# A change to a kernel

A Trainium2 kernel in raw Bass. Each change is traced through the code before it is run; then its result is given, and at the end why.

## The inputs

From the reference program:

~~~python
kernel_name = 'mk_decoder_postln_d1_seqx_r4_e032c2'
~~~

The reference program's inputs, by name, type and shape:

~~~text
x: float32 [4, 1024, 256]
ctx_1024: float32 [4, 154, 256]
L0_attn_Wq: float32 [256, 256]
L0_attn_Wk: float32 [256, 256]
L0_attn_Wv: float32 [256, 256]
L0_attn_Wo: float32 [256, 256]
L0_xattn_Wq: float32 [16, 256, 16]
L0_xattn_bq: float32 [16, 16]
L0_xattn_Wk: float32 [16, 256, 16]
L0_xattn_bk: float32 [16, 16]
L0_xattn_Wv: float32 [16, 256, 16]
L0_xattn_bv: float32 [16, 16]
L0_xattn_Wo: float32 [256, 256]
L0_xattn_bo: float32 [256]
L0_ffn_w_gate: float32 [704, 256]
L0_ffn_w_up: float32 [704, 256]
L0_ffn_w_down: float32 [256, 704]
~~~

## The kernel

This version passes the check below. Parts that the changes do not touch are left out, as marked.

~~~python
import concourse.bass as bass
from concourse import mybir
from contextlib import ExitStack
FP32 = mybir.dt.float32
BF16 = mybir.dt.bfloat16
U32 = mybir.dt.uint32
ALU = mybir.AluOpType
ACT = mybir.ActivationFunctionType
X = mybir.AxisListType.X
BATCH, SEQ, HID = 4, 1024, 256
HEADS, HD = 16, 16
CTX = 154
FF = 704
WINDOW = 256
P = 128
# ... lines 16 to 21 stand in the diff
ROWS = 100
NEG = -1.0e30
EPS = 1e-5
MAGIC = 2.0 ** 22
CTXP = 160
CTX2 = CTX - P
# ... lines 28 to 32 left out
NT = BATCH * SEQ // P
ROW_LAG = 2
FILL, STEADY, DRAIN = range(3)
class Signal:
    def __init__(self, sem, per, unit=1):
        self.sem, self.per, self.unit = sem, per, unit
    def value(self, it, k):
        return it * (self.per * self.unit) + (k * self.unit + 1)
def pass_slots(rows, with_probs, with_rows):
    lag = ROW_LAG if with_probs else 0
    slots = []
    for slot in range(PAIRS + 2 if with_probs else PAIRS):
        r = slot - lag
# ... lines 46 to 51 stand in the diff
        def sb(name, shape, dt=FP32):
            return ctx.enter_context(nc.sbuf_tensor(name, shape, dt))
        def pb(name, shape, dt=FP32):
            return ctx.enter_context(nc.psum_tensor(name, shape, dt))
        owned = {"sync": [], "tensor": [], "scalar": [], "vector": [], "gpsimd": []}
        def sig(engine, name, per, unit=1):
            sem = ctx.enter_context(nc.semaphore(name))
            owned[engine].append(sem)
            return Signal(sem, per, unit)
        def scratch(name, shape, dt):
            return nc.dram_tensor(name, shape, dt, kind="Internal").ap()
        x1_d = scratch("x1_d", (BATCH * NCHUNK, CHUNK, HID), FP32)
        x2_d = scratch("x2_d", (BATCH * NCHUNK, CHUNK, HID), FP32)
        q_d = [scratch(f"q_d{c}", (2, HID, CHUNK), BF16) for c in range(NCHUNK)]
        k_d = scratch("k_d", (2, HID, WINDOW), BF16)
        kx_d = scratch("kx_d", (2, HID, CTX), BF16)
        ident = sb("ident", [P, P])
        identb = sb("identb", [P, P], BF16)
        mask_f = sb("mask_f", [P, 2, P])
        mask_q = sb("mask_q", [P, 4, P], BF16)
# ... lines 72 to 75 left out
        ones3 = sb("ones3", [3, CHUNK], BF16)
        minus1 = sb("minus1", [P, 1])
        nmean_f = [sb(f"nmean_f{i}", [P, 1]) for i in range(2)]
        pow_c = sb("pow_c", [P, TILES])
# ... lines 80 to 82 left out
        area_f = sb("area_f", [P, 24 * CHUNK])
        area_b = sb("area_b", [P, NCHUNK * PAIRS * CHUNK], BF16)
# ... lines 85 to 102 left out
        xtok = [carve(TILES, HID) for c in range(NCHUNK)]
        probs = [carve(3, CHUNK) for i in range(4)]
        o_tok = [carve(TILES, GROUPS, 4, HD) for c in range(NCHUNK)]
        res = [carve(TILES, HID) for c in range(NCHUNK)]
        carve = carver(area_b)
        q_rows = [carve(PAIRS, CHUNK) for c in range(NCHUNK)]
# ... lines 109 to 116 left out
        k_lo = sb("k_lo", [P, KT, WINDOW], BF16)
# ... lines 118 to 121 left out
        v_sb = sb("v_sb", [P, 2, HEADS, 32])
# ... lines 123 to 126 left out
        nm_hi = [sb(f"nm_hi{c}", [HEADS, CHUNK], BF16) for c in range(NCHUNK)]
        nm_lo = [sb(f"nm_lo{c}", [HEADS, CHUNK], BF16) for c in range(NCHUNK)]
        oT_raw = [sb(f"oT_raw{i}", [P, CHUNK]) for i in range(2)]
        rsum = [sb(f"rsum{i}", [P, TILES, 4, 1]) for i in range(2)]
        o_hi = sb("o_hi", [P, KT, CHUNK], BF16)
        o_lo = sb("o_lo", [P, KT, CHUNK], BF16)
        stats = sb("stats", [P, TILES, 6])
        meanvar = sb("meanvar", [P, TILES, 2])
        carry = sb("carry", [P, 1])
        var_eps = sb("var_eps", [P, TILES])
        rstd = sb("rstd", [P, TILES])
        psum = pb("psum", [P, 8, CHUNK])
        ps_t, ps_r, ps_o, ps_m = psum[:, 0:3, :], psum[:, 3:5, :], psum[:, 5, :], psum[:, 6:8, :]
# ... lines 140 to 177 left out
        w_hi_made = ctx.enter_context(nc.semaphore("w_hi_made"))
        prep_dve = ctx.enter_context(nc.semaphore("prep_dve"))
        prep_pool = ctx.enter_context(nc.semaphore("prep_pool"))
# ... lines 181 to 187 stand in the diff
                self.k_out = sig("sync", f"{ph}_k_out", 2, 16)
                self.km_in = sig("sync", f"{ph}_km_in", 6, 16)
                self.kp_in = sig("sync", f"{ph}_kp_in", 6, 16)
# ... lines 191 to 200 left out
                self.row_ps = sig("tensor", f"{ph}_row_ps", rows * n)
                self.nm_ps = sig("tensor", f"{ph}_nm_ps", n)
                self.t_ps = sig("tensor", f"{ph}_t_ps", PAIRS * n)
                self.o_ps = sig("tensor", f"{ph}_o_ps", GROUPS * n)
                self.ot_ps = sig("tensor", f"{ph}_ot_ps", GROUPS * n)
                self.of_ps = sig("tensor", f"{ph}_of_ps", KT * n)
                self.y_ps = sig("tensor", f"{ph}_y_ps", TILES * n)
# ... lines 208 to 211 left out
                self.v_sb = sig("scalar", f"{ph}_v_sb", 2)
                self.nm_hi = sig("scalar", f"{ph}_nm_hi", n)
                self.probs = sig("scalar", f"{ph}_probs", PAIRS * n)
                self.o_raw = sig("scalar", f"{ph}_o_raw", GROUPS * n)
                self.o_hi = sig("scalar", f"{ph}_o_hi", KT * n)
# ... lines 217 to 219 left out
                self.k_lo = sig("vector", f"{ph}_k_lo", 2)
                self.row_max = sig("vector", f"{ph}_row_max", rows * n)
                self.nm_lo = sig("vector", f"{ph}_nm_lo", n)
# ... lines 223 to 229 stand in the diff
                self.y = sig("vector", f"{ph}_y", n)
                self.rstd = sig("gpsimd", f"{ph}_rstd", n)
        class FfnSignals:
            def __init__(self):
# ... lines 234 to 240 left out
                self.y_ps = sig("tensor", "ff_y_ps", 1)
# ... lines 242 to 264 left out
        SA, CA, F = AttentionSignals("sa", False), AttentionSignals("ca", True), FfnSignals()
# ... lines 266 to 293 left out
        def _(sp):
# ... lines 295 to 308 left out
            def attention(s, it, cross, x_d, y_d, before, stage):
                km, kp = (kx_rows_m, kx_rows_p) if cross else (k_rows_m, k_rows_p)
# ... lines 311 to 325 left out
                def load_residual(c):
                    sp.wait_ge(s.y_out[c].sem, s.y_out[c].value(it, 0))
                    if before is not None:
                        sp.wait_ge(before.y_out[c].sem, before.y_out[c].value(BATCH - 1, 1))
                    sp.dma_start(res[c][:, :, :], chunk_of(x_d, c)).then_inc(s.r_in[c].sem, 16)
# ... lines 331 to 348 left out
                def move_k(b):
                    sp.wait_ge(s.k_hi.sem, s.k_hi.value(it, 2 * b + 2))
                    sp.wait_ge(s.k_lo.sem, s.k_lo.value(it, 2 * b + 2))
# ... lines 352 to 356 left out
                def move_v(b):
                    sp.wait_ge(s.v_sb.sem, s.v_sb.value(it, 2 * b + 2))
# ... lines 359 to 363 left out
                def move_max(c):
                    b = c % 2
                    sp.wait_ge(s.nm_hi.sem, s.nm_hi.value(it, c + 1))
                    sp.wait_ge(s.nm_lo.sem, s.nm_lo.value(it, c + 1))
                    for j in range(2):
                        for part, src in enumerate((nm_hi[b], nm_lo[b])):
                            row = 96 + 2 * j + part
                            sp.dma_start(
                                q_rows[b][row:row + 1, :, :],
                                src[PAIRS * j:PAIRS * j + PAIRS, :]).then_inc(s.nm_in[b].sem, 16)
                def store(c):
                    sp.wait_ge(s.y.sem, s.y.value(it, c + 1))
                    sp.dma_start(chunk_of(y_d, c), res[c][:, :, :]).then_inc(s.y_out[c].sem, 16)
# ... lines 377 to 387 left out
                for c in range(NCHUNK):
# ... lines 389 to 393 left out
                    if stage == STEADY:
                        if c == 1:
                            sp.wait_ge(s.t_ps.sem, s.t_ps.value(it, NCHUNK * PAIRS))
# ... lines 397 to 400 left out
                        elif cross:
# ... lines 402 to 404 left out
            attention(SA, 0, False, t["x"], x1_d, None, FILL)
            with sp.Fori(0, BATCH - 1) as it:
                attention(SA, it, False, t["x"], x1_d, None, STEADY)
            attention(SA, BATCH - 1, False, t["x"], x1_d, None, DRAIN)
            attention(CA, 0, True, x1_d, x2_d, SA, FILL)
            with sp.Fori(0, BATCH - 1) as it:
                attention(CA, it, True, x1_d, x2_d, SA, STEADY)
            attention(CA, BATCH - 1, True, x1_d, x2_d, SA, DRAIN)
            for c in range(NCHUNK):
                sp.wait_ge(CA.y_out[c].sem, CA.y_out[c].value(BATCH - 1, 1))
            def slot(n, par, has, half):
# ... lines 416 to 435 left out
        def _(pe):
# ... lines 437 to 444 left out
            def attention(s, it, cross, stage):
                wq, wk, wv, wo = (CQ, CK, CV, CO) if cross else (SQ, SK, SV, SO)
                nkeys = CTX if cross else WINDOW
                km, kp = (kx_rows_m, kx_rows_p) if cross else (k_rows_m, k_rows_p)
                def weight(slot, k, lo, hi):
                    return (w_hi[:, slot, k, lo:hi], w_lo[:, slot, k, lo:hi])
# ... lines 451 to 465 stand in the diff
                    last.then_inc(s.xt_ps.sem, 1)
                def project_q(c):
                    pe.wait_ge(s.x_hi.sem, s.x_hi.value(it, c + 1))
                    pe.wait_ge(s.x_lo.sem, s.x_lo.value(it, c + 1))
                    for m in range(KT):
                        last = split_matmul(ps_m[:, m, :],
                                            [weight(wq, k, m * P, (m + 1) * P) for k in range(KT)],
                                            [(xT_hi[c % 2][:, k, :], xT_lo[c % 2][:, k, :]) for k in range(KT)],
                                            True, not cross)
                        if cross:
                            last = nc.tensor.matmul(ps_m[:, m, :], bias3[:, BQ, m * P:(m + 1) * P],
                                                    ones3[:, :], start=False, stop=True)
                        last.then_inc(s.q_ps.sem, 1)
                src_hi, src_lo = (cT_hi, cT_lo) if cross else (xT_hi[0], xT_lo[0])
                def project_k(c):
                    if cross:
                        pe.wait_ge(s.ctx_hi.sem, s.ctx_hi.value(it, c // 2 + 1))
                        pe.wait_ge(s.ctx_lo.sem, s.ctx_lo.value(it, c // 2 + 1))
                    for m in range(KT):
                        pe.wait_ge(s.q_lo.sem, s.q_lo.value(it, 2 * c + m + 1))
                        out = ps_m[:, m, 0:nkeys]
                        last = split_matmul(out, [weight(wk, k, m * P, (m + 1) * P) for k in range(KT)],
                                            [(src_hi[:, k, 0:nkeys], src_lo[:, k, 0:nkeys]) for k in range(KT)],
                                            True, not cross)
                        if cross:
                            last = nc.tensor.matmul(out, bias3[:, BK, m * P:(m + 1) * P],
                                                    ones3[:, 0:nkeys], start=False, stop=True)
                        last.then_inc(s.k_ps.sem, 1)
                def project_v(c):
                    for m in range(2):
                        pe.wait_ge(s.q_lo.sem, s.q_lo.value(it, 2 * c + m + 1))
                        a, b = m * P, min((m + 1) * P, nkeys)
                        out = ps_m[0:b - a, m, 0:HID]
                        last = split_matmul(out, [(src_hi[:, k, a:b], src_lo[:, k, a:b]) for k in range(KT)],
                                            [weight(wv, k, 0, HID) for k in range(KT)], True, not cross)
                        if cross:
# ... lines 502 to 554 stand in the diff
                    if g == 0:
# ... lines 556 to 561 stand in the diff
                        if cross:
                            last = nc.tensor.matmul(ps_t[:, j, :], kp[0:ROWS, g, j, 0:P], q, start=True, stop=True)
                        else:
                            nc.tensor.matmul(ps_t[:, j, :], kp[0:ROWS, g, j, 0:P], q, start=True, stop=False)
                            nc.tensor.matmul(ps_t[:, j, :].rearrange("p (w n) -> p w n", w=2)[:, :, 0:P],
                                             identb[:, :], mask_k[:, 0:2, :], start=False, stop=True)
                    if cross:
                        if g % 2:
                            for h in range(4):
                                gg, j = g - 1 + h // 2, h % 2
                                last = nc.tensor.matmul(ps_t[32 * h:32 * h + 32, 2, :],
                                                        kp[0:ROWS, gg, j, P:CTXP], q_rows[c][0:ROWS, gg, :],
                                                        start=True, stop=True)
                    else:
                        late = q.rearrange("p (w n) -> p w n", w=2)[:, :, P:2 * P]
                        for j in range(2):
                            nc.tensor.matmul(ps_t[:, 2, 256 * j:256 * j + 256].rearrange("p (w n) -> p w n", w=2),
                                             kp[0:ROWS, g, j, P:2 * P], late, start=j == 0, stop=False,
                                             skip_group_check=True)
                        last = nc.tensor.matmul(ps_t[:, 2, :].rearrange("p (w n) -> p w n", n=P), identb[:, :],
                                                mask_k[:, :, :], start=False, stop=True, skip_group_check=True)
                    last.then_inc(s.t_ps.sem, 1)
# ... lines 584 to 589 stand in the diff
                    for h in range(4):
                        v = vx_sb[:, 4 * grp + h, :] if cross else v_sb[:, 0, 4 * grp + h, :]
                        nc.tensor.matmul(ps_o[32 * h:32 * h + 32, :], v, pr[h // 2][:, h % 2, :],
                                         start=True, stop=False, skip_group_check=True)
                    if cross:
                        last = nc.tensor.matmul(ps_o[:, :], vx_blk[:, grp, :], pr[1][:, 2, :],
                                                start=False, stop=True, skip_group_check=True)
                    else:
                        for h in range(4):
                            late = ps_o[32 * h:32 * h + 32, :].rearrange("p (w n) -> p w n", w=2)[:, :, P:2 * P]
                            half = pr[h // 2][:, 2, 256 * (h % 2):256 * (h % 2) + 256]
                            last = nc.tensor.matmul(late, v_sb[:, 1, 4 * grp + h, :],
                                                    half.rearrange("p (w n) -> p w n", w=2),
                                                    start=False, stop=True, skip_group_check=True)
                    last.then_inc(s.o_ps.sem, 1)
                def transpose_out(c, grp):
# ... lines 606 to 631 stand in the diff
                    for tt in range(TILES):
# ... lines 633 to 641 stand in the diff
                        if cross:
                            last = nc.tensor.matmul(out, ones3[:, 0:P], bias3[:, BO, :], start=False, stop=True)
                        last.then_inc(s.y_ps.sem, 1)
                def passes(c_probs, c_rows):
                    for g, units in pass_slots(s.rows, c_probs is not None, c_rows is not None):
                        if g is not None and g < PAIRS:
                            scores(c_probs, g)
                        for n in units:
                            score_rows(c_rows, n)
                        if g is not None and g >= 2 and g % 2 == 0:
                            weigh_values(c_probs, g // 2 - 1)
# ... lines 653 to 662 stand in the diff
                    passes(c, c + 1 if more else None)
# ... lines 664 to 672 stand in the diff
                attention(SA, it, False, STEADY)
            attention(SA, BATCH - 1, False, DRAIN)
            attention(CA, 0, True, FILL)
            with pe.Fori(0, BATCH - 1) as it:
# ... lines 677 to 683 stand in the diff
                    region = psum[:, 4 * (pe_fills % 2):4 * (pe_fills % 2) + 2, :].rearrange("p b n -> p (b n)")
                    if pe_fills >= 2:
# ... lines 686 to 703 left out
            def slot(n, par, has, half):
# ... lines 705 to 713 left out
                if has(0):
                    pe.wait_ge(F.fx_hi.sem, F.fx_hi.value(n, 1))
                    pe.wait_ge(F.fx_lo.sem, F.fx_lo.value(n, 1))
                    for i, (bank, used, done) in enumerate(((ps_g, F.silu, F.g_ps), (ps_u, F.h, F.u_ps))):
                        if has(-1):
                            pe.wait_ge(used.sem, used.value(n - 1, 1))
                        for half_ in range(2):
                            cols = slice(half_ * HALF, (half_ + 1) * HALF)
                            last = split_matmul(bank[:, half_, 0:HALF],
# ... lines 723 to 734 left out
                if has(-3):
# ... lines 736 to 740 left out
                    split_matmul(ps_y[:, 0:HID], [(hT_hi[0:r, a, :], hT_lo[0:r, a, :]) for a, r in tiles],
                                 [(wdT[0][0:r, a, :], wdT[1][0:r, a, :]) for a, r in tiles],
                                 True, True).then_inc(F.y_ps.sem, 1)
            ffn_slots(pe, slot)
        @block.scalar
        def _(act):
            start_at_one(act, "scalar")
            act.wait_ge(w_loaded, 16)
            nc.scalar.copy(w_hi[:, :, :, :], w_f[:, :, :, :]).then_inc(w_hi_made, 1)
            def attention(s, it, cross, stage):
                def hi_x(c):
                    act.wait_ge(s.xt_ps.sem, s.xt_ps.value(it, c + 1))
                    nc.scalar.copy(xT_hi[c % 2][:, :, :], ps_m[:, :, :]).then_inc(s.x_hi.sem, 1)
                def hi_ctx(c):
                    act.wait_ge(s.ctx_in.sem, s.ctx_in.value(it, c // 2 + 1))
                    nc.scalar.copy(cT_hi[:, :, :], cT_f[:, :, :]).then_inc(s.ctx_hi.sem, 1)
                def hi_q(c):
                    for m in range(KT):
                        act.wait_ge(s.q_ps.sem, s.q_ps.value(it, 2 * c + m + 1))
                        nc.scalar.mul(q_hi[c % 2][:, m, :], ps_m[:, m, :], 0.25).then_inc(s.q_hi.sem, 1)
                def hi_k(c):
                    nkeys = CTX if cross else WINDOW
                    for m in range(KT):
                        act.wait_ge(s.k_ps.sem, s.k_ps.value(it, 2 * (c // 2) + m + 1))
                        nc.scalar.copy(k_hi[:, m, 0:nkeys], ps_m[:, m, 0:nkeys]).then_inc(s.k_hi.sem, 1)
                def values(c):
                    for m in range(2):
                        act.wait_ge(s.v_ps.sem, s.v_ps.value(it, 2 * (c // 2) + m + 1))
                        heads = ps_m[:, m, 0:HID].rearrange("p (h r) -> p h r", r=HD)
                        if not cross:
                            nc.scalar.copy(v_sb[:, m, :, 0:HD], heads).then_inc(s.v_sb.sem, 1)
                        elif m == 0:
                            nc.scalar.copy(vx_sb[:, :, 0:HD], heads).then_inc(s.v_sb.sem, 1)
                        else:
# ... lines 775 to 790 stand in the diff
                    banks = 3 if not cross or g % 2 else 2
                    nc.scalar.activation(probs[g % 4][:, 0:banks, :], ps_t[:, 0:banks, :],
                                         ACT.Exp).then_inc(s.probs.sem, 1)
                def raw_out(c, grp):
                    act.wait_ge(s.o_ps.sem, s.o_ps.value(it, c * GROUPS + grp + 1))
                    act.wait_ge(s.ot_ps.sem, s.ot_ps.value(it, max(0, c * GROUPS + grp - 1)))
                    nc.scalar.copy(oT_raw[grp % 2][:, :], ps_o[:, :]).then_inc(s.o_raw.sem, 1)
                def hi_heads(c):
                    for k in range(KT):
# ... lines 800 to 806 stand in the diff
                            exps(c_probs, g)
# ... lines 808 to 824 stand in the diff
                attention(SA, it, False, STEADY)
            attention(SA, BATCH - 1, False, DRAIN)
            attention(CA, 0, True, FILL)
            with act.Fori(0, BATCH - 1) as it:
                attention(CA, it, True, STEADY)
            attention(CA, BATCH - 1, True, DRAIN)
            for f, (hi, _, bank) in enumerate(weight_fills()):
                act.wait_ge(wt_ps, f + 1)
                nc.scalar.copy(hi, bank).then_inc(wt_hi, 1)
            def slot(n, par, has, half):
                if has(-3):
                    act.wait_ge(F.ht_ps.sem, F.ht_ps.value(n - 3, 1))
                    nc.scalar.copy(hT_hi[:, :, :], ps_h[:, 0:FFT * P].rearrange("p (a n) -> p a n", n=P)
# ... lines 838 to 844 left out
                if has(-4):
                    act.wait_ge(F.rstd.sem, F.rstd.value(n - 4, 1))
                    act.wait_ge(F.shift.sem, F.shift.value(n - 4, 1))
                    if has(-6):
                        act.wait_ge(F.y_out[par].sem, F.y_out[par].value(half(-6), 1))
# ... lines 850 to 857 left out
                if has(1):
                    act.wait_ge(F.xt_ps.sem, F.xt_ps.value(n + 1, 1))
                    nc.scalar.copy(fT_hi[1 - par][:, :, :], ps_x[:, 0:HID].rearrange("p (k n) -> p k n", k=KT)
# ... lines 861 to 863 left out
        def _(dve):
# ... lines 865 to 874 left out
            nc.vector.tensor_copy(identb[:, :], ident[:, :])
            nc.vector.tensor_copy(mask_q[:, :, :], mask_f[:, 0:1, :].to_broadcast([P, 4, P]))
            nc.vector.tensor_copy(mask_k[:, :, :], mask_f[:, 1:2, :].to_broadcast([P, 4, P]))
            dve.wait_ge(prep_pool, 1)
            for g in range(PAIRS):
                nc.vector.tensor_copy(k_rows_p[96:ROWS, g, :, :], sel_f[96:ROWS, :, :])
                nc.vector.tensor_copy(kx_rows_p[96:ROWS, g, :, 0:CTX], sel_f[96:ROWS, :, 0:CTX])
# ... lines 882 to 886 left out
            for part in (1, 0):
                out = bias3 if part == 0 else bias_r
                link(nc.vector.scalar_tensor_tensor(out[:, :, :], bias_p[:, part], bias_e[:, part:part + 1],
                                                    bias_r[:, :, :], ALU.mult, ALU.add))
# ... lines 891 to 898 left out
            for i, w in enumerate((wg_f[0], wg_f[1], wd_f)):
# ... lines 900 to 908 left out
                flat = w[:, :, :].rearrange("p a k -> p (a k)")
                link(nc.vector.tensor_scalar(magic.bitcast(U32), flat.bitcast(U32), 0x7F800000, 0x00400000,
                                             ALU.bitwise_and, ALU.bitwise_or))
                nc.vector.tensor_scalar(magic, magic, 1.5, MAGIC, ALU.max, ALU.mult).then_inc(wq_steps, 1)
            def attention(s, it, cross, stage):
                def lo_x(c):
                    dve.wait_ge(s.x_hi.sem, s.x_hi.value(it, c + 1))
                    nc.vector.tensor_tensor(xT_lo[c % 2][:, :, :], ps_m[:, :, :], xT_hi[c % 2][:, :, :],
                                                             ALU.subtract).then_inc(s.x_lo.sem, 1)
                def lo_q(c):
                    for m in range(KT):
                        dve.wait_ge(s.q_hi.sem, s.q_hi.value(it, 2 * c + m + 1))
                        nc.vector.scalar_tensor_tensor(
                            q_lo[c % 2][:, m, :], ps_m[:, m, :], 0.25, q_hi[c % 2][:, m, :], ALU.mult, ALU.subtract).then_inc(s.q_lo.sem, 1)
                def lo_k(c):
                    nkeys = CTX if cross else WINDOW
                    for m in range(KT):
                        dve.wait_ge(s.k_hi.sem, s.k_hi.value(it, 2 * (c // 2) + m + 1))
                        nc.vector.tensor_tensor(
# ... lines 928 to 946 stand in the diff
                    heads = ps_m[:, grp % 2, :].rearrange("p (t h r) -> p t h r", t=TILES, h=4)
                    nc.vector.reciprocal(rsum[grp % 2][:, :, :, :], heads[:, :, :, HD:HD + 1]).then_inc(s.o_rsum.sem, 1)
                    dve.wait_ge(s.o_rsum.sem, s.o_rsum.value(it, c * GROUPS + grp + 1))
                    nc.vector.tensor_tensor(
                        o_tok[c][:, :, grp, :, :], heads[:, :, :, 0:HD],
                        rsum[grp % 2][:, :, :, :].to_broadcast([P, TILES, 4, HD]), ALU.mult).then_inc(s.o_tok.sem, 1)
# ... lines 953 to 968 stand in the diff
                    for tt in range(TILES):
                        last = nc.vector.bn_aggr(meanvar[:, tt, :], stats[:, tt, :])
                    last.then_inc(s.aggr.sem, 1)
                    dve.wait_ge(s.aggr.sem, s.aggr.value(it, c + 1))
                    nc.vector.tensor_scalar(var_eps[:, :], meanvar[:, :, 1], EPS, None, ALU.add).then_inc(s.var.sem, 1)
                    dve.wait_ge(s.rstd.sem, s.rstd.value(it, c + 1))
                    for tt in range(TILES):
                        last = nc.vector.tensor_scalar(res[c][:, tt, :], res[c][:, tt, :], meanvar[:, tt, 0:1],
                                                       rstd[:, tt:tt + 1], ALU.subtract, ALU.mult)
                    last.then_inc(s.y.sem, 1)
                def passes(c_probs, c_rows):
                    for g, units in pass_slots(s.rows, c_probs is not None, c_rows is not None):
# ... lines 981 to 983 left out
                            normalise(c_probs, (g - 3) // 2)
                def lo_ctx(c):
# ... lines 986 to 1003 stand in the diff
                    passes(c, c + 1 if more else None)
# ... lines 1005 to 1012 stand in the diff
                attention(SA, it, False, STEADY)
            attention(SA, BATCH - 1, False, DRAIN)
            attention(CA, 0, True, FILL)
            with dve.Fori(0, BATCH - 1) as it:
                attention(CA, it, True, STEADY)
            attention(CA, BATCH - 1, True, DRAIN)
            for f, (hi, lo, bank) in enumerate(weight_fills()):
                dve.wait_ge(wt_hi, f + 1)
                nc.vector.tensor_tensor(lo, bank, hi, ALU.subtract).then_inc(wt_lo, 1)
# ... lines 1022 to 1034 left out
            def add_magic(n, absolute, steps, total, norm, magic, summed):
# ... lines 1036 to 1038 left out
                nc.vector.tensor_tensor(summed[:, :], norm[:, :], magic[:, :], ALU.add).then_inc(total.sem, 1)
            def slot(n, par, has, half):
# ... lines 1041 to 1050 left out
                if has(2):
                    dve.wait_ge(F.xf_in[par].sem, F.xf_in[par].value(half(2), 1))
# ... lines 1053 to 1069 left out
                if has(-3):
                    dve.wait_ge(F.y_ps.sem, F.y_ps.value(n - 3, 1))
                    dve.wait_ge(F.xr_in[1 - par].sem, F.xr_in[1 - par].value(half(-3), 1))
# ... lines 1073 to 1086 left out
        def _(pool):
# ... lines 1088 to 1110 left out
            for i, w in enumerate((wg_f[0], wg_f[1], wd_f)):
                pool.wait_ge(wq_steps, i + 1)
                blocks = w[:, :, :].rearrange("p a (b n) -> p (a b) n", n=BLK)
                flat = w[:, :, :].rearrange("p a k -> p (a k)")
# ... lines 1115 to 1152 left out
def kernel(x, ctx_1024, L0_attn_Wq, L0_attn_Wk, L0_attn_Wv, L0_attn_Wo, L0_xattn_Wq, L0_xattn_bq, L0_xattn_Wk,
# ... lines 1154 to 1158 left out
    def rows(w):
# ... lines 1160 to 1191 left out
~~~

## The check

Each version is built for the chip and then run in the instruction-level simulator with its race detector on. The run must end, and the outputs must be finite and agree with the reference within bounds. A version can fail by a data race, a semaphore race, a deadlock, NaN or inf, wrong values, a read of memory that it has not written, or a refusal by the build. The simulator fills memory that was never written with NaN and refuses most reads of bytes that still belong to an earlier tile.

## Change 1, to the kernel above

~~~diff
--- before.py
+++ after.py
@@ -16,6 +16,7 @@
 CHUNK = 512
 NCHUNK = SEQ // CHUNK
 TILES = CHUNK // P
+YBANKS = TILES * HID // CHUNK
 KT = HID // P
 PAIRS = HEADS // 2
 GROUPS = HEADS // 4
@@ -46,6 +47,11 @@
         units = range(r * rows // PAIRS, (r + 1) * rows // PAIRS) if with_rows and 0 <= r < PAIRS else range(0)
         slots.append((slot if with_probs else None, units))
     return slots
+def row_unit(n, cross):
+    if cross:
+        return n // PAIRS, n % PAIRS, 1
+    window, r = n // 12, n % 12
+    return (2 * window, 2 * r, 2) if r < 4 else (2 * window + 1, r - 4, 1)
 def build_program(nc, t):
     ctx = ExitStack()
     with ctx, nc.allow_non_contiguous_dma(reason="small strided weight loads"):
@@ -181,7 +187,7 @@
         prepared = ctx.enter_context(nc.semaphore("prepared"))
         class AttentionSignals:
             def __init__(self, ph, cross):
-                n, rows = NCHUNK, 16 if cross else 12
+                n, rows = NCHUNK, 32 if cross else 24
                 self.rows = rows
                 self.x_in = [sig("sync", f"{ph}_x_in{c}", 1, 16) for c in range(n)]
                 self.ctx_in = sig("sync", f"{ph}_ctx_in", 1 if cross else 0, 16)
@@ -223,7 +229,7 @@
                 self.o_rsum = sig("vector", f"{ph}_o_rsum", GROUPS * n)
                 self.o_tok = sig("vector", f"{ph}_o_tok", GROUPS * n)
                 self.o_lo = sig("vector", f"{ph}_o_lo", KT * n)
-                self.res = sig("vector", f"{ph}_res", TILES * n)
+                self.res = sig("vector", f"{ph}_res", YBANKS * n)
                 self.stat = sig("vector", f"{ph}_stat", TILES * n)
                 self.aggr = sig("vector", f"{ph}_aggr", n)
                 self.var = sig("vector", f"{ph}_var", n)
@@ -451,15 +457,13 @@
                 def transpose_x(c):
                     x_in = s.x_in[c % 2]
                     pe.wait_ge(x_in.sem, x_in.value(it, c // 2 + 1))
-                    if c >= 1:
-                        pe.wait_ge(s.nm_lo.sem, s.nm_lo.value(it, c))
-                    if c >= 2:
-                        pe.wait_ge(s.o_tok.sem, s.o_tok.value(it, (c - 1) * GROUPS))
-                    elif c == 1:
-                        pe.wait_ge(s.k_lo.sem, s.k_lo.value(it, 2))
-                    elif cross:
-                        pe.wait_ge(SA.res.sem, SA.res.value(BATCH - 1, NCHUNK * TILES))
                     for k in range(KT):
+                        if c >= 2:
+                            pe.wait_ge(s.o_tok.sem, s.o_tok.value(it, (c - 2) * GROUPS + 3 + k))
+                        elif c == 1:
+                            pe.wait_ge(s.k_lo.sem, s.k_lo.value(it, k + 1))
+                        elif cross:
+                            pe.wait_ge(SA.res.sem, SA.res.value(BATCH - 1, NCHUNK * YBANKS))
                         for tt in range(TILES):
                             last = nc.tensor.transpose(ps_m[:, k, tt * P:(tt + 1) * P],
                                                        xtok[c % 2][:, tt, k * P:(k + 1) * P], ident[:, :])
@@ -502,53 +506,39 @@
                             last = nc.tensor.matmul(out, ones3[:, 0:b - a], bias3[:, BV, :],
                                                     start=False, stop=True)
                         last.then_inc(s.v_ps.sem, 1)
-                def project(c):
-                    transpose_x(c)
-                    project_q(c)
-                    if c % 2 == 0:
-                        project_k(c)
-                    else:
-                        project_v(c)
                 def score_rows(c, n):
                     if n == 0:
                         q_in = s.q_in[c % 2]
                         pe.wait_ge(q_in.sem, q_in.value(it, 3 * (c // 2) + 3))
                         if c % 2 == 0:
                             pe.wait_ge(s.km_in.sem, s.km_in.value(it, 6 * (c // 2) + 6))
-                    pe.wait_ge(s.row_max.sem, s.row_max.value(it, c * s.rows + n))
+                        if c >= 1:
+                            pe.wait_ge(s.res.sem, s.res.value(it, (c - 1) * YBANKS))
+                    pe.wait_ge(s.row_max.sem, s.row_max.value(it, max(0, c * s.rows + n - 1)))
+                    tt, g0, np_ = row_unit(n, cross)
+                    q = [q_rows[c % 2][0:96, g0 + i, tt * P:(tt + 1) * P] for i in range(np_)]
                     if cross:
-                        tt, g0, np_ = n // 4, n % 4 * 2, 2
+                        last = nc.tensor.matmul(ps_r[:, n % 2, 0:2 * CTX].rearrange("p (j n) -> p j n", j=2),
+                                                q[0], km[0:96, g0, :, 0:CTX], start=True, stop=True)
+                    elif np_ == 2:
+                        for i in range(2):
+                            nc.tensor.matmul(
+                                ps_r[:, n % 2, 256 * i:256 * i + 256].rearrange("p (j n) -> p j n", j=2), q[i],
+                                km[0:96, g0 + i, :, 0:P], start=i == 0, stop=False, skip_group_check=True)
+                        last = nc.tensor.matmul(ps_r[:, n % 2, :].rearrange("p (j n) -> p j n", n=P),
+                                                identb[:, :], mask_q[:, :, :], start=False, stop=True,
+                                                skip_group_check=True)
                     else:
-                        tt, r = n // 6 * 2, n % 6
-                        tt, g0, np_ = (tt, r * 4, 4) if r < 2 else (tt + 1, (r - 2) * 2, 2)
-                    q = [q_rows[c % 2][0:96, g0 + i, tt * P:(tt + 1) * P] for i in range(np_)]
-                    for i in range(np_):
-                        if cross:
-                            last = nc.tensor.matmul(ps_r[:, i, 0:2 * CTX].rearrange("p (j n) -> p j n", j=2),
-                                                    q[i], km[0:96, g0 + i, :, 0:CTX], start=True, stop=True)
-                        elif np_ == 4:
-                            half = ps_r[:, i // 2, 256 * (i % 2):256 * (i % 2) + 256]
-                            nc.tensor.matmul(half.rearrange("p (j n) -> p j n", j=2), q[i],
-                                             km[0:96, g0 + i, :, 0:P], start=i % 2 == 0, stop=False,
-                                             skip_group_check=True)
-                            if i % 2:
-                                last = nc.tensor.matmul(ps_r[:, i // 2, :].rearrange("p (j n) -> p j n", n=P),
-                                                        identb[:, :], mask_q[:, :, :], start=False, stop=True,
-                                                        skip_group_check=True)
-                        else:
-                            bank = ps_r[:, i, :].rearrange("p (j n) -> p j n", j=2)
-                            nc.tensor.matmul(bank, q[i], km[0:96, g0 + i, :, :], start=True, stop=False)
-                            last = nc.tensor.matmul(bank[:, :, P:2 * P], identb[:, :], mask_q[:, 0:2, :],
-                                                    start=False, stop=True)
+                        bank = ps_r[:, n % 2, :].rearrange("p (j n) -> p j n", j=2)
+                        nc.tensor.matmul(bank, q[0], km[0:96, g0, :, :], start=True, stop=False)
+                        last = nc.tensor.matmul(bank[:, :, P:2 * P], identb[:, :], mask_q[:, 0:2, :],
+                                                start=False, stop=True)
                     last.then_inc(s.row_ps.sem, 1)
                 def transpose_max(c):
                     pe.wait_ge(s.row_max.sem, s.row_max.value(it, (c + 1) * s.rows))
-                    if c == 0:
-                        pe.wait_ge(s.k_lo.sem, s.k_lo.value(it, 1))
-                    else:
-                        pe.wait_ge(s.o_tok.sem, s.o_tok.value(it, (c - 1) * GROUPS + 3))
+                    pe.wait_ge(s.o_raw.sem, s.o_raw.value(it, c * GROUPS))
                     for tt in range(TILES):
-                        last = nc.tensor.transpose(ps_m[0:HEADS, 0, tt * P:(tt + 1) * P],
+                        last = nc.tensor.transpose(ps_o[0:HEADS, tt * P:(tt + 1) * P],
                                                    nmax[c % 2][:, tt, :, :].rearrange("p j g -> p (j g)"), ident[:, :])
                     last.then_inc(s.nm_ps.sem, 1)
                 def scores(c, g):
@@ -556,6 +546,7 @@
                         pe.wait_ge(s.nm_in[c].sem, s.nm_in[c].value(it, 4))
                         if c == 0:
                             pe.wait_ge(s.kp_in.sem, s.kp_in.value(it, 6))
+                        pe.wait_ge(s.o_lo.sem, s.o_lo.value(it, c * KT))
                     pe.wait_ge(s.probs.sem, s.probs.value(it, c * PAIRS + g))
                     q = q_rows[c][0:ROWS, g, :]
                     for j in range(2):
@@ -584,6 +575,8 @@
                 def weigh_values(c, grp):
                     pe.wait_ge(s.probs.sem, s.probs.value(it, c * PAIRS + 2 * grp + 2))
                     pe.wait_ge(s.o_raw.sem, s.o_raw.value(it, c * GROUPS + grp))
+                    if grp == 0:
+                        pe.wait_ge(s.nm_lo.sem, s.nm_lo.value(it, c + 1))
                     if cross and c == 0 and grp == 0:
                         pe.wait_ge(s.vx_in.sem, s.vx_in.value(it, 4))
                     pr = [probs[(2 * grp + i) % 4] for i in range(2)]
@@ -606,26 +599,22 @@
                     pe.wait_ge(s.o_raw.sem, s.o_raw.value(it, c * GROUPS + grp + 1))
                     if grp >= 2:
                         pe.wait_ge(s.o_tok.sem, s.o_tok.value(it, c * GROUPS + grp - 1))
+                    elif c == 0:
+                        pe.wait_ge(s.v_sb.sem, s.v_sb.value(it, grp + 1))
+                    elif stage == STEADY:
+                        pe.wait_ge(s.k_lo.sem, s.k_lo.value(it, 2 + grp + 1))
                     else:
-                        pe.wait_ge(s.res.sem, s.res.value(it, max(0, c * TILES - 1 + grp)))
-                        if c == 0:
-                            pe.wait_ge(s.v_sb.sem, s.v_sb.value(it, grp + 1))
+                        pe.wait_ge(s.o_tok.sem, s.o_tok.value(it, 3 + grp))
                     for tt in range(TILES):
                         last = nc.tensor.transpose(ps_m[:, grp % 2, tt * P:(tt + 1) * P],
                                                    oT_raw[grp % 2][:, tt * P:(tt + 1) * P], ident[:, :])
                     last.then_inc(s.ot_ps.sem, 1)
                 def transpose_heads(c):
                     pe.wait_ge(s.o_tok.sem, s.o_tok.value(it, (c + 1) * GROUPS))
-                    if c == 0:
-                        pe.wait_ge(s.nm_lo.sem, s.nm_lo.value(it, 2))
                     for k in range(KT):
-                        if stage == STEADY and c == 0:
-                            pe.wait_ge(s.k_lo.sem, s.k_lo.value(it, 2 + k + 1))
-                        elif stage == STEADY:
-                            pe.wait_ge(s.v_sb.sem, s.v_sb.value(it, 2 + k + 1))
                         for tt in range(TILES):
                             last = nc.tensor.transpose(
-                                ps_m[:, k, tt * P:(tt + 1) * P],
+                                ps_t[:, k, tt * P:(tt + 1) * P],
                                 o_tok[c][:, tt, 2 * k:2 * k + 2, :, :].rearrange("p g h r -> p (g h r)"), ident[:, :])
                         last.then_inc(s.of_ps.sem, 1)
                 def project_out(c):
@@ -633,9 +622,7 @@
                         if tt == 0:
                             pe.wait_ge(s.o_hi.sem, s.o_hi.value(it, (c + 1) * KT))
                             pe.wait_ge(s.o_lo.sem, s.o_lo.value(it, (c + 1) * KT))
-                        if tt >= 2:
-                            pe.wait_ge(s.res.sem, s.res.value(it, c * TILES + tt - 1))
-                        out = ps_m[:, tt % 2, 0:HID]
+                        out = ps_r[:, tt // 2, HID * (tt % 2):HID * (tt % 2) + HID]
                         cols = slice(tt * P, (tt + 1) * P)
                         last = split_matmul(out, [(o_hi[:, k, cols], o_lo[:, k, cols]) for k in range(KT)],
                                             [weight(wo, k, 0, HID) for k in range(KT)], True, not cross)
@@ -653,10 +640,14 @@
                         if g is not None and g >= 3 and g % 2:
                             transpose_out(c_probs, (g - 3) // 2)
                 if stage == FILL:
-                    project(0)
+                    transpose_x(0)
+                    project_q(0)
+                    project_k(0)
                     passes(None, 0)
                     transpose_max(0)
-                    project(1)
+                    transpose_x(1)
+                    project_q(1)
+                    project_v(1)
                     return
                 for c in range(NCHUNK):
                     more = c == 0 or stage == STEADY
@@ -664,9 +655,15 @@
                     if more:
                         transpose_max(c + 1)
                     if stage == STEADY:
-                        project(c + 2)
+                        transpose_x(c + 2)
                     transpose_heads(c)
+                    if stage == STEADY:
+                        project_q(c + 2)
                     project_out(c)
+                    if stage == STEADY and c == 0:
+                        project_k(c + 2)
+                    elif stage == STEADY:
+                        project_v(c + 2)
             pe.wait_ge(prepared, 1)
             attention(SA, 0, False, FILL)
             with pe.Fori(0, BATCH - 1) as it:
@@ -677,7 +674,7 @@
                 attention(CA, it, True, STEADY)
             attention(CA, BATCH - 1, True, DRAIN)
             pe.wait_ge(wq_pool, 3 * 3)
-            pe.wait_ge(CA.res.sem, CA.res.value(BATCH - 1, TILES * NCHUNK))
+            pe.wait_ge(CA.res.sem, CA.res.value(BATCH - 1, NCHUNK * YBANKS))
             pe_fills = 0
             for i in range(2):
                 for k in range(KT):
@@ -775,16 +772,7 @@
                             nc.scalar.copy(vx_tmp[:, :], ps_m[0:CTX2, 1, 0:HID]).then_inc(s.v_sb.sem, 1)
                 def hi_max(c):
                     act.wait_ge(s.nm_ps.sem, s.nm_ps.value(it, c + 1))
-                    nc.scalar.copy(nm_hi[c % 2][:, :], ps_m[0:HEADS, 0, :]).then_inc(s.nm_hi.sem, 1)
-                def split(c):
-                    hi_x(c)
-                    if cross and c % 2 == 0:
-                        hi_ctx(c)
-                    hi_q(c)
-                    if c % 2 == 0:
-                        hi_k(c)
-                    else:
-                        values(c)
+                    nc.scalar.copy(nm_hi[c % 2][:, :], ps_o[0:HEADS, :]).then_inc(s.nm_hi.sem, 1)
                 def exps(c, g):
                     act.wait_ge(s.t_ps.sem, s.t_ps.value(it, c * PAIRS + g + 1))
                     act.wait_ge(s.o_ps.sem, s.o_ps.value(it, max(0, c * GROUPS + g // 2 - 1)))
@@ -800,7 +788,7 @@
                         act.wait_ge(s.of_ps.sem, s.of_ps.value(it, c * KT + k + 1))
                         if k == 0:
                             act.wait_ge(s.y_ps.sem, s.y_ps.value(it, c * TILES))
-                        nc.scalar.copy(o_hi[:, k, :], ps_m[:, k, :]).then_inc(s.o_hi.sem, 1)
+                        nc.scalar.copy(o_hi[:, k, :], ps_t[:, k, :]).then_inc(s.o_hi.sem, 1)
                 def passes(c_probs):
                     for g in range(PAIRS + 2):
                         if g < PAIRS:
@@ -808,17 +796,31 @@
                         if g >= 2 and g % 2 == 0:
                             raw_out(c_probs, g // 2 - 1)
                 if stage == FILL:
-                    split(0)
+                    hi_x(0)
+                    if cross:
+                        hi_ctx(0)
+                    hi_q(0)
+                    hi_k(0)
                     hi_max(0)
-                    split(1)
+                    hi_x(1)
+                    hi_q(1)
+                    values(1)
                     return
                 for c in range(NCHUNK):
                     passes(c)
                     if c == 0 or stage == STEADY:
                         hi_max(c + 1)
                     if stage == STEADY:
-                        split(c + 2)
+                        hi_x(c + 2)
                     hi_heads(c)
+                    if stage == STEADY:
+                        if cross and c == 0:
+                            hi_ctx(c + 2)
+                        hi_q(c + 2)
+                        if c == 0:
+                            hi_k(c + 2)
+                        else:
+                            values(c + 2)
             act.wait_ge(prepared, 1)
             attention(SA, 0, False, FILL)
             with act.Fori(0, BATCH - 1) as it:
@@ -928,19 +930,14 @@
                             k_lo[:, m, 0:nkeys], ps_m[:, m, 0:nkeys], k_hi[:, m, 0:nkeys], ALU.subtract).then_inc(s.k_lo.sem, 1)
                 def maxima(c, n):
                     dve.wait_ge(s.row_ps.sem, s.row_ps.value(it, c * s.rows + n + 1))
-                    if cross:
-                        tt, g0, np_ = n // 4, n % 4 * 2, 2
-                        scores_ = ps_r[:, :, 0:2 * CTX].rearrange("p g (j n) -> p g j n", j=2)
-                    else:
-                        tt, r = n // 6 * 2, n % 6
-                        tt, g0, np_ = (tt, r * 4, 4) if r < 2 else (tt + 1, (r - 2) * 2, 2)
-                        flat = ps_r[:, :, :].rearrange("p b n -> p (b n)")
-                        scores_ = flat.rearrange("p (g j n) -> p g j n", g=np_, j=2)
+                    tt, g0, np_ = row_unit(n, cross)
+                    width = 2 * CTX if cross else CHUNK
+                    scores_ = ps_r[:, n % 2, 0:width].rearrange("p (g j n) -> p g j n", g=np_, j=2)
                     out = nmax[c % 2][:, tt, :, g0:g0 + np_].rearrange("p j g -> p g j")
                     nc.vector.tensor_reduce(out, scores_, X, ALU.max, negate=True).then_inc(s.row_max.sem, 1)
                 def lo_max(c):
                     dve.wait_ge(s.nm_hi.sem, s.nm_hi.value(it, c + 1))
-                    nc.vector.tensor_tensor(nm_lo[c % 2][:, :], ps_m[0:HEADS, 0, :], nm_hi[c % 2][:, :],
+                    nc.vector.tensor_tensor(nm_lo[c % 2][:, :], ps_o[0:HEADS, :], nm_hi[c % 2][:, :],
                                                               ALU.subtract).then_inc(s.nm_lo.sem, 1)
                 def normalise(c, grp):
                     dve.wait_ge(s.ot_ps.sem, s.ot_ps.value(it, c * GROUPS + grp + 1))
@@ -953,16 +950,17 @@
                 def lo_heads(c):
                     for k in range(KT):
                         dve.wait_ge(s.o_hi.sem, s.o_hi.value(it, c * KT + k + 1))
-                        nc.vector.tensor_tensor(o_lo[:, k, :], ps_m[:, k, :], o_hi[:, k, :],
+                        nc.vector.tensor_tensor(o_lo[:, k, :], ps_t[:, k, :], o_hi[:, k, :],
                                                                  ALU.subtract).then_inc(s.o_lo.sem, 1)
                 def layer_norm(c):
                     dve.wait_ge(s.r_in[c].sem, s.r_in[c].value(it, 1))
+                    for i in range(YBANKS):
+                        dve.wait_ge(s.y_ps.sem, s.y_ps.value(it, c * TILES + 2 * i + 2))
+                        pair = res[c][:, 2 * i:2 * i + 2, :]
+                        nc.vector.tensor_tensor(pair, ps_r[:, i, :].rearrange("p (t n) -> p t n", t=2), pair,
+                                                ALU.add).then_inc(s.res.sem, 1)
                     for tt in range(TILES):
-                        dve.wait_ge(s.y_ps.sem, s.y_ps.value(it, c * TILES + tt + 1))
-                        nc.vector.tensor_tensor(res[c][:, tt, :], ps_m[:, tt % 2, 0:HID],
-                                                res[c][:, tt, :], ALU.add).then_inc(s.res.sem, 1)
-                    for tt in range(TILES):
-                        dve.wait_ge(s.res.sem, s.res.value(it, c * TILES + tt + 1))
+                        dve.wait_ge(s.res.sem, s.res.value(it, c * YBANKS + tt // 2 + 1))
                         nc.vector.bn_stats(stats[:, tt, :], res[c][:, tt, :]).then_inc(s.stat.sem, 1)
                     dve.wait_ge(s.stat.sem, s.stat.value(it, (c + 1) * TILES))
                     nc.vector.memset(carry[:, :], 0.0)
@@ -986,18 +984,16 @@
                     dve.wait_ge(s.ctx_hi.sem, s.ctx_hi.value(it, c // 2 + 1))
                     nc.vector.tensor_tensor(cT_lo[:, :, :], cT_f[:, :, :], cT_hi[:, :, :],
                                             ALU.subtract).then_inc(s.ctx_lo.sem, 1)
-                def split(c):
-                    lo_x(c)
-                    if cross and c % 2 == 0:
-                        lo_ctx(c)
-                    lo_q(c)
-                    if c % 2 == 0:
-                        lo_k(c)
                 if stage == FILL:
-                    split(0)
+                    lo_x(0)
+                    if cross:
+                        lo_ctx(0)
+                    lo_q(0)
+                    lo_k(0)
                     passes(None, 0)
                     lo_max(0)
-                    split(1)
+                    lo_x(1)
+                    lo_q(1)
                     return
                 for c in range(NCHUNK):
                     more = c == 0 or stage == STEADY
@@ -1005,8 +1001,14 @@
                     if more:
                         lo_max(c + 1)
                     if stage == STEADY:
-                        split(c + 2)
+                        lo_x(c + 2)
                     lo_heads(c)
+                    if stage == STEADY:
+                        if cross and c == 0:
+                            lo_ctx(c + 2)
+                        lo_q(c + 2)
+                        if c == 0:
+                            lo_k(c + 2)
                     layer_norm(c)
             attention(SA, 0, False, FILL)
             with dve.Fori(0, BATCH - 1) as it:
~~~

### Trace

1. The diff, in order.
   - `YBANKS` = 4*256/512 = 2. `row_unit` maps a row unit to (tile, first pair, pair count).
   - `rows` becomes 32 (cross) or 24 (self), which sizes `row_ps` and `row_max`. `res` now counts 2 per chunk.
   - `transpose_x` waits per bank of `ps_m` (PSUM banks 6, 7) and drops its `nm_lo` wait.
   - `score_rows`/`maxima` use one bank of `ps_r` (3, 4) per unit, alternating by `n % 2`.
   - `transpose_max`, `hi_max` and `lo_max` move to `ps_o` (bank 5).
   - `transpose_heads`, `hi_heads` and `lo_heads` move to `ps_t` (banks 0, 1).
   - `project_out` and the residual add move to `ps_r`, with two tiles per bank.
   - `transpose_out` gets new waits. `scores` gains an `o_lo` wait and `weigh_values` an `nm_lo` wait.
   - `project`/`split` are dissolved and interleaved with the head work on PE, ACT and DVE.

2. Unit maps. Self: n=0..3 gives tile 0, pairs 0,2,4,6, two pairs each; n=4..11 gives tile 1, pairs 0..7; n=12 gives tile 2, pair 0; n=23 gives tile 3, pair 7. Cross: n=31 gives tile 3, pair 7. All tiles and pairs are covered once. `pass_slots` gives 3 or 4 units per slot on both engines. Views: a two-pair unit fills 256*i with (j=2, n=128), and DVE reads `(g j n)` with g=2, j=2, n=128. A one-pair unit is j=2, n=256; cross is 308 = 2*154. These agree with what PE writes. In the two-pair unit `start=i == 0` clears the whole bank's bits, so i=1 overwrites its own columns and the mask matmul then adds, as the Trainium skill's PSUM page describes.

3. Can a row unit overwrite a bank still being read? The wait is `max(0, c * s.rows + n - 1)`. At c=0, n=2 it asks for 1 maximum, which is unit 0, the same bank. At c=1, n=0 (self) it asks for 23, so units 0..22; bank 0 last held unit 22. At n=1 it asks for 24, covering unit 23. Rows are even, so parity holds across chunks. Closed.

4. `ps_r` now also holds the output projection. `score_rows(2, 0)` in STEADY waits `s.res.value(it, (c - 1) * YBANKS)`, that is 2 adds, both of `layer_norm(0)`. At c=1 it is `value(it, 0)`, all four of the previous batch. In the other direction, `project_out(c)` follows `transpose_max(c + 1)`, which waited for every `row_max` of that chunk.
   Does DRAIN c=1 leave a gap? There `passes(1, None)` has no score rows, hence no `res` wait, and `project_out(1)` overwrites what `layer_norm(0)` reads. `transpose_heads(1)` waits for o_tok 8. On DVE those normalisations come after `layer_norm(0)`, in which `dve.wait_ge(s.res.sem, ...)` waits for both adds before `bn_stats`. So o_tok 8 implies those reads completed. Ordered.

5. Phase change: CA `score_rows(0, ...)` has no `res` wait of its own. CA `transpose_x(0)` earlier on PE waits `SA.res.value(BATCH - 1, NCHUNK * YBANKS)`, which with per=4 is the last add. The FFN fills wait for `CA.res` likewise.

6. Two output tiles share a bank. tt=1 starts a new group with start=True in columns 256..511; this clears bits, not tile 0's data, and tile 0's group has already stopped. The cross bias matmul lands within its own columns before the next start. DVE waits y_ps 2i+2, so bank 3 is read only after tiles 0 and 1, while PE goes on in bank 4. The add has one PSUM and one SBUF input, of shape [P,2,256]. `bn_stats` waits `c * YBANKS + tt // 2 + 1`: tt=3, c=1 asks for 4. Good.

7. `ps_o`. `transpose_max(c+1)` waits o_raw (c+1)*4, so ACT has copied every group of chunk c. In FILL that is `value(0, 0)`, already met; for CA the SA copies were needed by PE's own transposes. ACT reads, then DVE reads after `nm_hi`, then `weigh_values(c, 0)` waits `nm_lo.value(it, c + 1)`. Batch it, chunk 0: nm_lo stands at 2it+2 after its fill, and the wait asks for 2it+1+1. Exact.

8. `ps_t`. Before `transpose_heads(c)`, PE itself waited for probs c*8+8 in `weigh_values(c, 3)`, so the last Exp has read banks 0-2. Afterwards `project_out` waits o_lo (c+1)*2, and `scores` at g=0 waits again. `o_lo` follows `o_hi`, so both readers are done. `o_hi` reuse keeps its y_ps wait, and `lo_heads` follows it.

9. `ps_m`, bank by bank.
   - `transpose_x(2)`: k=0 asks o_tok 3 (group 2, bank 6), k=1 asks 4 (group 3, bank 7). `transpose_x(3)`: 7 and 8.
   - FILL c=1: k_lo k+1 after `project_k(0)`.
   - `project_q` waits both x halves; `project_k` and `project_v` wait q_lo per m.
   - `transpose_out(0, grp)`: the last user is `project_v`, read by ACT alone; v_sb grp+1 fits, since the fill of batch it brings the count to 2it+3.
   - `transpose_out(1, grp)` STEADY: the last user is `project_k(2)`, so k_lo 2+grp+1 closes it. DRAIN: the last user is group grp+2 of chunk 0, o_tok 3+grp.
   
   The removed `nm_lo` waits guarded a use of `ps_m` that no longer exists.

10. Does the interleaving deadlock? STEADY c=0 tail on PE: nm, x, heads, q, out, k. ACT: hi_max, hi_x, hi_heads, hi_ctx, hi_q, hi_k. DVE: lo_max, lo_x, lo_heads, lo_ctx, lo_q, lo_k, layer_norm. `project_out` needs only o_hi and o_lo, which precede q's splits on both engines, and `project_k` needs q_lo and, in cross, ctx_hi and ctx_lo. No cycle appears. The new `res` wait of `score_rows(2, 0)` needs r_in[0]; the removed lines already demanded res 3 and 4 inside `passes(1)`, ahead of the last `t_ps`, so the sync queue's `t_ps` wait cannot sit before that load. The remaining sync order is left out.

11. SBUF reuse after reordering. `xT_hi[0]` is rewritten after `xt_ps(2)`, which PE signals after `project_v(1)`; `project_v(3)` still finds chunk 2's data. `cT_hi` is rewritten behind the same signal. `k_rows_m` reads by `score_rows(1)` precede `project_k(2)`. `v_sb` is rewritten after `v_ps`, behind `weigh_values(1, 3)`. `nmax[c % 2]` is rewritten only after `row_ps` of a later chunk, which PE issues after `transpose_max`; the Trainium skill's TensorE page states that matmuls complete in program order.

12. Nothing found breaks. The riskiest new access is DRAIN's `project_out(1)` into `ps_r`, which `transpose_heads`' o_tok wait closes through DVE's own wait on `res`. The residual risk is a left-out line that uses the old counts. The forecast is that the version passes.

Verdict before the run: it passes the check (chance of passing: 90 in 100).

### Result

The version passed the check.

## Why change 1 passed

A near version failed with a data race:

~~~text
PsumBankConflict: PSUM bank conflict (core 0): DVE READ(psum) and the earlier PE WRITE(psum) both use PSUM bank 3, partitions 0-31, and nothing orders them: the earlier instruction is PE instruction #556 and engine DVE is only synchronized with PE instructions through #550.
Prior Instruction I-1536 :  PE Matmult out=[dt.float32@psum_set+1792:[[4096, 128], [1, 256]]] in=[dt.bfloat16@w_hi_set+1792:[[4096, 128], [1, 256]], dt.bfloat16@o_lo_set+640:[[1024, 128], [1, 128]]] start_tensor_calc=False stop_tensor_calc=True tile_size=(128, 128) tile_position=(0, 0)  update:S[sa_y_ps]++1
[cut]
~~~

From that version to this one (the hunks that bear on the fault; 4 others are left out):

~~~diff
--- before.py
+++ after.py
@@ -17,4 +17,5 @@
 NCHUNK = SEQ // CHUNK
 TILES = CHUNK // P
+YBANKS = TILES * HID // CHUNK
 KT = HID // P
 PAIRS = HEADS // 2
@@ -954,11 +955,11 @@
                 def layer_norm(c):
                     dve.wait_ge(s.r_in[c].sem, s.r_in[c].value(it, 1))
+                    for i in range(YBANKS):
+                        dve.wait_ge(s.y_ps.sem, s.y_ps.value(it, c * TILES + 2 * i + 2))
+                        pair = res[c][:, 2 * i:2 * i + 2, :]
+                        nc.vector.tensor_tensor(pair, ps_r[:, i, :].rearrange("p (t n) -> p t n", t=2), pair,
+                                                ALU.add).then_inc(s.res.sem, 1)
                     for tt in range(TILES):
-                        dve.wait_ge(s.y_ps.sem, s.y_ps.value(it, c * TILES + tt + 1))
-                        nc.vector.tensor_tensor(res[c][:, tt, :],
-                                                ps_r[:, tt // 2, HID * (tt % 2):HID * (tt % 2) + HID],
-                                                res[c][:, tt, :], ALU.add).then_inc(s.res.sem, 1)
-                    for tt in range(TILES):
-                        dve.wait_ge(s.res.sem, s.res.value(it, c * TILES + tt + 1))
+                        dve.wait_ge(s.res.sem, s.res.value(it, c * YBANKS + tt // 2 + 1))
                         nc.vector.bn_stats(stats[:, tt, :], res[c][:, tt, :]).then_inc(s.stat.sem, 1)
                     dve.wait_ge(s.stat.sem, s.stat.value(it, (c + 1) * TILES))
~~~

The easiest place to break is the residual add. `project_out` writes `ps_r[:, tt // 2, HID * (tt % 2):HID * (tt % 2) + HID]`, so tiles 0 and 1 share bank 3, and tiles 2 and 3 share bank 4. Disjoint columns do not help: the Trainium skill's PSUM page keeps engines apart by bank × quadrant, and the message applies the same rule.

The near version waited `c * TILES + tt + 1`. Its first add could start after tile 0 alone, while PE was filling tile 1 in the same bank. The message fits: the PE write starts at element 1792 = 3*512 + 256, the second half of bank 3, and its `o_lo` operand at 640 = 512 + 128 is k=1, tt=1. It is tile 1's closing matmul, which updates `sa_y_ps`. DVE was synchronised only through #550, six instructions before #556. The reader is cut off; it is likely tile 0's add.

Here `s.y_ps.value(it, c * TILES + 2 * i + 2)` holds each add until both tiles of its bank are complete, and one add reads the whole bank. `YBANKS` makes `res` count those adds, and `bn_stats` waits for `tt // 2 + 1` of them. Reuse of the banks is held by the `res` wait in `score_rows`, and in DRAIN by the o_tok wait of `transpose_heads`.

The trace in hindsight. Step 6 decided it: "DVE waits y_ps 2i+2, so bank 3 is read only after tiles 0 and 1" is the very order whose absence the near version's message reports.

Recounted and agreeing: the unit maps, row_max 23 and 24 at c=1, o_tok 3, 4, 7 and 8, nm_lo 2it+2, and `res` 4 for tt=3, c=1. Step 12 ranked DRAIN's `project_out(1)` as riskiest; step 4's o_tok chain does close it, but the narrower risk was the shared bank.

Step 10 rested partly on the left-out order of the sync queue; the pass settles that this build does not deadlock in the simulator. Nothing here was run on a chip.

To carry over. When matmul outputs are packed two to a PSUM bank in the same partitions, check that each reader on another engine waits for the last writer of the whole bank, not only of its own columns, or that the next writer waits for that reader, and, where the number of reads changes, that counts on the reader's semaphore are rescaled.
